# A change to a kernel

A Trainium2 kernel in raw Bass. Each change is traced through the code before it is run; then its result is given, and at the end why.

## The inputs

The reference program's inputs, by name, type and shape:

~~~text
x: float32 [32, 56, 128]
ctx_768: float32 [32, 1500, 96]
g_xattn: float32 [1]
g_ffn: float32 [1]
L0_xattn_Wq: float32 [128, 128]
L0_xattn_bq: float32 [128]
L0_xattn_Wk: float32 [96, 128]
L0_xattn_bk: float32 [128]
L0_xattn_Wv: float32 [96, 128]
L0_xattn_bv: float32 [128]
L0_xattn_Wo: float32 [128, 128]
L0_xattn_bo: float32 [128]
L0_ffn_Wg: float32 [128, 8]
L0_ffn_bg: float32 [8]
L0_ffn_W1: float32 [8, 128, 512]
L0_ffn_b1: float32 [8, 512]
L0_ffn_W2: float32 [8, 512, 128]
L0_ffn_b2: float32 [8, 128]
~~~

## The kernel

This version passes the check below. Parts that the changes do not touch are left out, as marked.

~~~python
from contextlib import ExitStack
import concourse.bass as bass
from concourse import mybir
F32 = mybir.dt.float32
F32R = mybir.dt.float32r
ALU = mybir.AluOpType
ACT = mybir.ActivationFunctionType
AX_X = mybir.AxisListType.X
P = 128
def gated_xattn_moe(nc, x, ctx, g_xattn, g_ffn, Wq, bq, Wk, bk, Wv, bv, Wo, bo,
                    Wg, bg, W1, b1, W2, b2, out):
    B, NQ, D = x.shape
    _, NK, KD = ctx.shape
    HEADS = 16
    HD = D // HEADS
    SCALE = float(HD) ** -0.5
    LN_EPS, GATE_EPS = 1e-5, 1e-12
    KT = 12
    KP = NK // KT
    HQ = HEADS * NQ
    HALF = HQ // 2
    SIDE = P // 2
    CR = KD + 1
    GT = 4
    NG = KT // GT
    CK = GT * KP
    MT = HQ // P
    MN = MT * NG
    PAIRS = HEADS // 2
    PQ = 2 * NQ
    VW = 32
    J, R = 4, 2
    TOK = B * NQ
    TT = TOK // P
    NE, HID = W1.shape[0], W1.shape[2]
    SL = HID // P
# ... lines 37 to 42 stand in the diff
    with ExitStack() as stack:
        def sb(name, shape, dt=F32):
            return stack.enter_context(nc.sbuf_tensor(name, shape, dt))
        def psum(name, shape):
            return stack.enter_context(nc.psum_tensor(name, shape, F32))
        def sem(name):
            return stack.enter_context(nc.semaphore(name))
        x1_dram = nc.dram_tensor("x1_scratch", [TOK, D], F32, kind="Internal").ap()
        scores_ps = psum("scores_ps", [P, 2, 2, 512])
        prep_ps = psum("prep_ps", [P, 2, 512])
        pv_ps = psum("pv_ps", [P, 512])
        misc_ps = psum("misc_ps", [P, 512])
        ident = sb("ident", [P, P])
        head_mask = sb("head_mask", [P, HEADS])
        side_mask = sb("side_mask", [P, HEADS // 2])
        minus_half = sb("minus_half", [NQ, 1])
        ln_eps_c = sb("ln_eps_c", [NQ, 1])
# ... lines 60 to 70 stand in the diff
        bo_b = sb("bo_b", [NQ, D])
        bo_gated = sb("bo_gated", [NQ, D])
        wg = sb("wg", [P, NE])
        wg_h = sb("wg_h", [P, NE], F32R)
# ... lines 75 to 79 left out
        w2 = sb("w2", [P, NU, D])
        b2_r = sb("b2_r", [2 * NE, D])
        b2_h = sb("b2_h", [2 * NE, D], F32R)
        b2_l = sb("b2_l", [2 * NE, D], F32R)
# ... lines 84 to 92 stand in the diff
        q_h = [sb(f"q_h{k}", [P, HEADS, NQ], F32R) for k in range(2)]
        q_lh = [sb(f"q_lh{k}", [P, 2, HEADS // 2, NQ], F32R) for k in range(2)]
        q_full = sb("q_full", [P, NQ])
        q_round = sb("q_round", [P, NQ], F32R)
        q_pair = sb("q_pair", [P, 2, NQ])
        val_all = sb("val_all", [P, 2, KT, PAIRS, VW])
        val = [val_all[0:KP, k] for k in range(2)]
        prob = [sb(f"prob{k}", [KP, HQ]) for k in range(2)]
        x_res = [sb(f"x_res{k}", [NQ, D]) for k in range(2)]
        x_bo = [sb(f"x_bo{k}", [NQ, D]) for k in range(2)]
        x1 = [sb(f"x1_{k}", [NQ, D]) for k in range(2)]
        xn = sb("xn", [NQ, D])
# ... lines 105 to 109 left out
        xn2 = sb("xn2", [NQ, D])
        part_max = sb("part_max", [P, MT, NG])
        neg_max = sb("neg_max", [P, MT])
        acc = sb("acc", [P, R, 2, NQ])
        den_inv = sb("den_inv", [NQ, HEADS])
        heads = sb("heads", [NQ, D])
# ... lines 116 to 135 left out
        early_loaded = sem("early_loaded")
# ... lines 137 to 147 left out
        weights_split = sem("weights_split")
        bo_ready = sem("bo_ready")
        b1_transposed = sem("b1_transposed")
# ... lines 151 to 154 left out
        ln_done = [sem(f"ln{n}_done") for n in (1, 2)]
        xn_transposed = sem("xn_transposed")
        xnT_copied = sem("xnT_copied")
        q_projected = sem("q_projected")
        q_copied = sem("q_copied")
        q_rounded = sem("q_rounded")
        q_split = sem("q_split")
# ... lines 162 to 169 stand in the diff
        k_copied = sem("k_copied")
# ... lines 171 to 179 stand in the diff
        exp_done = sem("exp_done")
        pv_done = sem("pv_done")
        acc_copied = sem("acc_copied")
# ... lines 183 to 192 left out
        x2_l_ready = sem("x2_l_ready")
# ... lines 194 to 223 left out
        def is_first(b):
            return isinstance(b, int) and b == 0
        def uses(b, k):
            return 16 * (b // 2) + 16 if isinstance(b, int) else 8 * (b - k) + 16
        block = stack.enter_context(nc.Block())
        @block.sync
        def _(sp):
            for b in range(2):
                sp.dma_start(x_res[b][:], x[b]).then_inc(x_res_loaded[b], 16)
                sp.dma_start(nat[b][:, :, 0:KD], ctx_v[b]).then_inc(nat_loaded[b], 16)
            def load_ctx(b, k):
# ... lines 235 to 245 stand in the diff
            def load_x(b, k):
                sp.wait_ge(x_bo_ready, b - 1)
                sp.wait_ge(ln_done[0], b - 1)
                sp.dma_start(x_res[k][:], x[b]).then_inc(x_res_loaded[k], 16)
            def main(b, k, ahead, more):
# ... lines 251 to 253 left out
                if ahead >= 1:
                    copy_keys(c, m)
                if not is_first(b):
# ... lines 257 to 264 stand in the diff
            sp.dma_start(w2[:], W2.rearrange("e (s p) d -> p (e s) d", p=P)).then_inc(w_loaded, 16)
            with sp.Fori(0, (B - 4) // 2) as i:
                main(2 * i + 1, 1, 2, True)
# ... lines 268 to 271 left out
            for k in range(2):
                sp.wait_ge(x1_stored[k], 16 * (B // 2))
            sp.dma_start(tok[:], x1_tok).then_inc(x1_loaded, 16)
            for n in range(4):
                sp.wait_ge(y_ready, n + 1)
                tiles = slice(4 * n, min(4 * n + 4, TT))
                sp.dma_start(out_tok[:, tiles], tok[:, tiles]).then_inc(out_stored, 16)
            sp.wait_ge(out_stored, 64)
        @block.gpsimd
        def _(pool):
            nc.gpsimd.memset(ident[:], 0.0).then_inc(blanks_ready, 1)
            for k in range(2):
                nc.gpsimd.memset(nat[k][:, :, KD:CR], 1.0).then_inc(ones_ready, 1)
# ... lines 285 to 294 left out
            nc.gpsimd.affine_select(out=head_mask[:], in_=head_mask[:], compare_op=ALU.is_ge, fill=0.0,
                                    base=0, pattern=[[-HD, HEADS]], channel_multiplier=1).then_inc(consts_ready, 1)
# ... lines 297 to 301 left out
            nc.gpsimd.affine_select(out=head_mask[:], in_=head_mask[:], compare_op=ALU.is_ge, fill=0.0,
                                    base=HD - 1, pattern=[[HD, HEADS]], channel_multiplier=-1).then_inc(consts_ready, 1)
# ... lines 304 to 316 left out
            def diagonals(b, k):
                pool.wait_ge(q_copied, b + 1)
# ... lines 319 to 324 left out
                for n in range(2):
                    last = nc.gpsimd.tensor_tensor(
                        out=q_lh[k][:, n],
                        in0=q_pair[:, n:n + 1, :].to_broadcast([P, HEADS // 2, NQ]),
                        in1=side_mask[:].rearrange("p (h a) -> p h a", a=1).to_broadcast([P, HEADS // 2, NQ]),
                        op=ALU.mult)
                last.then_inc(q_lh_ready, 1)
            def residual_bias(b, k, first):
                pool.wait_ge(x_res_loaded[k], uses(b, k))
                if not first:
                    pool.wait_ge(x1_ready, b - 1)
                    pool.wait_ge(x1_stored[k], uses(b, k) - 16)
                nc.gpsimd.tensor_tensor(out=x_bo[k][:], in0=x_res[k][:], in1=bo_gated[:],
# ... lines 338 to 341 left out
            for n, rows in ((0, slice(SIDE, P)), (1, slice(0, SIDE))):
                for k in range(2):
                    nc.gpsimd.memset(key_h1[k][n][rows].bitcast(F32), 1.0).then_inc(ones_ready, 1)
# ... lines 345 to 347 left out
            pool.wait_ge(ones_ready, 8)
            root(0, 2)
            pool.wait_ge(bo_ready, 1)
# ... lines 351 to 356 stand in the diff
                if ahead >= 1:
                    residual_bias(b + 1, 1 - k, is_first(b))
                if ahead >= 2:
# ... lines 360 to 362 left out
            pool.wait_ge(scored, KT * B)
            pool.wait_ge(w_loaded, 32)
            for e in range(NE):
                nc.gpsimd.tensor_copy(w1_h[:, e], w1[:, e]).then_inc(w1_h_ready, 1)
                pool.wait_ge(w1_h_ready, e + 1)
                nc.gpsimd.tensor_tensor(out=w1_l[:, e], in0=w1[:, e], in1=w1_h[:, e].bitcast(F32),
                                        op=ALU.subtract).then_inc(w1_split, 1)
        @block.scalar
        def _(act):
            H0, H1 = slice(0, SIDE), slice(SIDE, P)
            for dst, src in ((wk_rows[0:KD, :], Wk), (wk_rows[KD:CR, :], row(bk)),
                             (wq[:, 0, :], Wq), (wq[:, 1, H0], Wq[:, H1]), (wq[:, 1, H1], Wq[:, H0]),
                             (bq_c[:, 0:1], column(bq)), (bq_c[H0, 1:2], column(bq)[H1]), (bq_c[H1, 1:2], column(bq)[H0]),
                             (wv_rows[0:KD, :], Wv), (wv_rows[KD:CR, :], row(bv)),
                             (gate_in[:, 0:1], row(g_xattn).to_broadcast([P, 1])),
                             (gate_in[:, 1:2], row(g_ffn).to_broadcast([P, 1])),
                             (bo_b[:], row(bo).to_broadcast([NQ, D]))):
                act.dma_start(dst, src).then_inc(early_loaded, 16)
            for dst, src in ((wo[:], Wo), (wg[:], Wg), (bg_b[:], row(bg).to_broadcast([P, NE])),
# ... lines 382 to 396 stand in the diff
            def copy_xnT(b):
                act.wait_ge(xn_transposed, b + 1)
                nc.scalar.activation(xnT[:], misc_ps[:, 0:NQ], ACT.Copy).then_inc(xnT_copied, 1)
            def copy_q(b):
                act.wait_ge(q_projected, b + 1)
                if not is_first(b):
                    act.wait_ge(q_lh_ready, b)
                nc.scalar.activation(q_pair[:], misc_ps[:, P + NQ:P + 2 * NQ].rearrange("p (a q) -> p a q", a=1)
# ... lines 405 to 415 stand in the diff
                                     misc_ps[0:KP, :].rearrange("k (t p d) -> k t p d", t=GT, d=2 * HD),
                                     ACT.Copy).then_inc(val_copied, 1)
            def finish_acc(b):
                act.wait_ge(pv_done, KT * b + KT)
                nc.scalar.activation(acc[:].rearrange("p r a q -> p (r a q)"), pv_ps[:, 0:R * PQ],
                                     ACT.Copy).then_inc(acc_copied, 1)
            def finish_heads(b):
                act.wait_ge(heads_transposed, b + 1)
                nc.scalar.activation(headsT[:], misc_ps[:, 0:NQ], ACT.Copy).then_inc(headsT_copied, 1)
            def tokens_high(b):
                act.wait_ge(x2_transposed, b + 1)
# ... lines 427 to 450 stand in the diff
                        act.wait_ge(pv_done, KT * b + t - 1)
                    nc.scalar.activation(prob[t % 2][:].rearrange("p (n q) -> p n q", n=2),
                                         scores_ps[0:KP, t % 2, :, 0:HALF], ACT.Exp,
# ... lines 454 to 481 stand in the diff
            tokens_high(B - 1)
            act.wait_ge(gate_step, 3)
            nc.scalar.activation(lexp[:], logit[:], ACT.Exp).then_inc(gate_exp, 1)
            with act.Fori(0, CH) as n:
                for u in range(NU):
# ... lines 487 to 489 left out
                    nc.scalar.activation(gelu[:, u % 3, :], scores_ps[:, (u % 4) // 2, u % 2, 0:HALF], ACT.Gelu,
                                         bias=b1_c[:, u:u + 1]).then_inc(gelu_done, 1)
                act.wait_ge(summed, NU * n + NU)
                nc.scalar.activation(sumT[:, bass.ds(n * HALF, HALF)], pv_ps[:, 0:HALF],
                                     ACT.Copy).then_inc(sum_copied, 1)
        @block.vector
        def _(dve):
            H0, H1 = slice(0, SIDE), slice(SIDE, P)
            def norm_stats(n, src, b):
                nc.vector.bn_stats(stats[n][:], src).then_inc(ln_stats[n], 1)
                dve.wait_ge(ln_stats[n], b + 1)
            def norm_var(n):
                nc.vector.bn_aggr(mean_var[n][:], stats[n][:]).then_inc(ln_var[n], 1)
            def norm_apply(n, dst, src, b):
# ... lines 504 to 522 stand in the diff
                dve.wait_ge(q_rounded, b + 1)
                nc.vector.tensor_tensor(q_pair[H0, 0, :], q_full[H0], q_round[H0].bitcast(F32), ALU.subtract)
                nc.vector.tensor_tensor(q_pair[H1, 1, :], q_full[H1], q_round[H1].bitcast(F32), ALU.subtract
                                        ).then_inc(q_split, 1)
            def reduce_chunk(b, n):
                dve.wait_ge(max_scored, MN * b + n + 1)
                nc.vector.reduce_max(part_max[:, n // NG, n % NG:n % NG + 1], prep_ps[:, n % 2, 0:CK],
                                     AX_X).then_inc(max_reduced, 1)
# ... lines 531 to 541 stand in the diff
                nc.vector.reciprocal(den_inv[:].rearrange("q (n a) -> q n a", a=1),
                                     misc_ps[0:NQ, :].rearrange("q (n w) -> q n w", w=VW)[:, :, 2 * HD:2 * HD + 1]
                                     ).then_inc(den_ready, 1)
# ... lines 545 to 552 left out
            def residual(b, k):
                dve.wait_ge(projected, b + 1)
                dve.wait_ge(x_bo_ready, b + 1)
                nc.vector.scalar_tensor_tensor(out=x1[k][:], in0=misc_ps[0:NQ, 0:D], scalar=gate_tanh[0:NQ, 0:1],
# ... lines 557 to 559 left out
            def tokens_low(b):
                dve.wait_ge(x2_h_ready, b + 1)
                cols = bass.ds(b * NQ, NQ)
                nc.vector.tensor_tensor(x2_l[:, cols], misc_ps[:, 0:NQ], x2_h[:, cols].bitcast(F32), ALU.subtract
                                        ).then_inc(x2_l_ready, 1)
            def load_stats(b, k):
                dve.wait_ge(x_res_loaded[k], uses(b, k))
                norm_stats(0, x_res[k][:], b)
# ... lines 568 to 614 stand in the diff
                        if t == 5:
                            residual(b - 1, m)
                            if ahead == 0:
# ... lines 618 to 644 stand in the diff
            norm_var(1)
            norm_apply(1, xn2[:], x1[1][:], B - 1)
            tokens_low(B - 1)
# ... lines 648 to 655 left out
            step(nc.vector.tensor_tensor(logit[:], misc_ps[:, 0:TT * NE].rearrange("p (t e) -> p t e", e=NE),
# ... lines 657 to 659 left out
            step(nc.vector.tensor_tensor(logit[:], logit[:], over_experts(lmax[:]), ALU.subtract))
# ... lines 661 to 682 left out
            step(nc.vector.tensor_tensor(gate_hl[:, :, NE:2 * NE], gates[:], gate_hl[:, :, 0:NE].bitcast(F32),
                                         ALU.subtract))
            for n in range(4):
                w = min(4, TT - 4 * n) * P
                dve.wait_ge(gates_transposed, n + 1)
                nc.vector.tensor_copy(gT2[:, 512 * n:512 * n + w], prep_ps[0:2 * NE, n % 2, 0:w]
                                      ).then_inc(gates_copied, 1)
            with dve.Fori(0, CH) as n:
                for u in range(NU):
# ... lines 692 to 696 left out
                    nc.vector.tensor_tensor(gated[:, u % 3, :], prep_ps[:, (u // SL) % 2, 0:HALF], gelu[:, u % 3, :],
                                            ALU.mult).then_inc(gated_done, 1)
            dve.wait_ge(x1_loaded, 16)
            for n in range(4):
                dve.wait_ge(y_transposed, n + 1)
                w = min(4, TT - 4 * n)
                tiles = tok[:, 4 * n:4 * n + w, :].rearrange("p t d -> p (t d)")
                nc.vector.scalar_tensor_tensor(out=tiles, in0=scores_ps[:, n // 2, n % 2, 0:w * P],
                                               scalar=gate_tanh[:, 1:2], in1=tiles,
                                               op0=ALU.mult, op1=ALU.add).then_inc(y_ready, 1)
# ... lines 707 to 721 stand in the diff
                last.then_inc(ctx_transposed, 1)
            def transpose_xn(b):
                nc.tensor.transpose(misc_ps[:, 0:NQ], xn[:], ident[0:NQ, 0:NQ]).then_inc(xn_transposed, 1)
            def project_q(b):
                pe.wait_ge(xnT_copied, 1 if is_first(b) else b + 2)
                for n in range(2):
                    last = mm(misc_ps[:, P + n * NQ:P + (n + 1) * NQ], wq[:, n, :], xnT[:], start=True, stop=True)
# ... lines 729 to 755 stand in the diff
                    pe.wait_ge(q_h_ready, b + 1)
                    pe.wait_ge(k_l_ready, NG * b + 2)
                elif n == 1:
                    pe.wait_ge(k_l_ready, NG * b + 3)
                else:
                    pe.wait_ge(max_reduced, MN * b + n - 1)
                g = n % NG
                mm(prep_ps[:, n % 2, 0:CK], q_h[k][:].rearrange("p h q -> p (h q)")[:, n // NG * P:(n // NG + 1) * P],
# ... lines 764 to 782 stand in the diff
                mm(o, key_hl[k][n][:, t, :], q_lh[k][:, n].rearrange("p h q -> p (h q)"), start=True, stop=False)
                last = mm(o, key_h1[k][n][:, t, :],
                          q_h[k][:].rearrange("p h q -> p (h q)")[:, n * HALF:(n + 1) * HALF],
                          start=False, stop=True)
                if n == 1:
                    last.then_inc(scored, 1)
            def value_tile(b, k, t, first):
                pe.wait_ge(exp_done, KT * b + t + 1)
                if t == 0:
                    pe.wait_ge(val_copied, NG * b + NG)
                    if not first:
                        pe.wait_ge(acc_copied, b)
                for r in range(R):
                    for j in range(J):
                        p = J * r + j
                        last = mm(pv_ps[VW * j:VW * j + VW, r * PQ:(r + 1) * PQ], val[k][:, t, p, :],
                                  prob[t % 2][:, p * PQ:(p + 1) * PQ], start=(t == 0 and r == 0), stop=(t == KT - 1),
                                  skip_group_check=True)
                last.then_inc(pv_done, 1)
            def transpose_acc(b):
                for r in range(R):
                    for a in range(2):
                        n = 2 * r + a
                        last = nc.tensor.transpose(misc_ps[0:NQ, n * P:(n + 1) * P], acc[:, r, a, :], ident[:])
                last.then_inc(acc_transposed, 1)
            def transpose_heads(b):
                nc.tensor.transpose(misc_ps[:, 0:NQ], heads[:], ident[0:NQ, 0:NQ]).then_inc(heads_transposed, 1)
            def project(b):
                pe.wait_ge(headsT_copied, b + 1)
                mm(misc_ps[0:NQ, 0:D], headsT[:], wo[:], start=True, stop=True).then_inc(projected, 1)
            def transpose_x2(b):
                nc.tensor.transpose(misc_ps[:, 0:NQ], xn2[:], ident[0:NQ, 0:NQ]).then_inc(x2_transposed, 1)
            pe.wait_ge(consts_ready, 1)
# ... lines 816 to 878 stand in the diff
                        if t == 2:
                            transpose_acc(b - 1)
                        if t == 3:
# ... lines 882 to 902 stand in the diff
            pe.wait_ge(x2_l_ready, B - 1)
            transpose_acc(B - 1)
            pe.wait_ge(heads_ready, B)
            transpose_heads(B - 1)
            project(B - 1)
# ... lines 908 to 914 stand in the diff
                mm(o, x2_h[:, t * P:(t + 1) * P], wg_l[:], start=False, stop=False)
                last = mm(o, x2_l[:, t * P:(t + 1) * P], wg_h[:], start=False, stop=True)
            last.then_inc(logits_done, 1)
            pe.wait_ge(gate_step, GATE_STEPS)
            for n in range(4):
# ... lines 920 to 922 left out
                for t in range(4 * n, 4 * n + w):
                    last = nc.tensor.transpose(prep_ps[0:2 * NE, n % 2, (t % 4) * P:(t % 4 + 1) * P],
                                               gate_hl[:, t, :].bitcast(F32), ident[:])
                last.then_inc(gates_transposed, 1)
# ... lines 927 to 929 left out
            with pe.Fori(0, CH) as n:
                tokens = bass.ds(n * HALF, HALF)
                def hidden(u):
                    e, s = u // SL, u % SL
                    o = scores_ps[:, (u % 4) // 2, u % 2, 0:HALF]
                    wh = w1_h[:, e, s * P:(s + 1) * P]
                    mm(o, wh, x2_h[:, tokens], start=True, stop=False)
                    mm(o, wh, x2_l[:, tokens], start=False, stop=False)
# ... lines 938 to 963 left out
            for n in range(4):
                pe.wait_ge(sum_copied, min(4, (4 * n + 4) * P // HALF + 1))
                w = min(4, TT - 4 * n)
                for t in range(4 * n, 4 * n + w):
                    last = nc.tensor.transpose(scores_ps[:, n // 2, n % 2, (t % 4) * P:(t % 4 + 1) * P],
                                               sumT[:, t * P:(t + 1) * P], ident[:])
                last.then_inc(y_transposed, 1)
# ... lines 971 to 990 left out
~~~

## The check

Each version is built for the chip and then run in the instruction-level simulator with its race detector on. The run must end, and the outputs must be finite and agree with the reference within bounds. A version can fail by a data race, a semaphore race, a deadlock, NaN or inf, wrong values, a read of memory that it has not written, or a refusal by the build. The simulator fills memory that was never written with NaN and refuses most reads of bytes that still belong to an earlier tile.

## Change 1, to the kernel above

~~~diff
--- before.py
+++ after.py
@@ -37,6 +37,7 @@
     NU = NE * SL
     CH = TOK // HALF
     TOP = 2
+    VALUE_STEPS = (0, 5, 6)
     GATE_STEPS = 19
     EARLY_LOADS, LATE_LOADS = 13, 6
     assert KT * KP == NK and MT * P == HQ and TT * P == TOK and CH * HALF == TOK and D == P
@@ -60,11 +61,7 @@
         wq = sb("wq", [P, 2, D])
         bq_c = sb("bq_c", [P, 2])
         wk_rows = sb("wk_rows", [CR, D])
-        wk_h = sb("wk_h", [CR, D], F32R)
-        wk_l = sb("wk_l", [CR, D], F32R)
         wv_rows = sb("wv_rows", [CR, D])
-        wv_h = sb("wv_h", [CR, D], F32R)
-        wv_l = sb("wv_l", [CR, D], F32R)
         wo = sb("wo", [P, D])
         gate_in = sb("gate_in", [P, 2])
         gate_tanh = sb("gate_tanh", [P, 2])
@@ -84,9 +81,10 @@
         lower = sb("lower", [P, NE, NE])
         expert_pick = sb("expert_pick", [2 * NE, NE, P], F32R)
         nat = [sb(f"nat{k}", [KP, KT, CR]) for k in range(2)]
-        ctx_h = sb("ctx_h", [CR, KT, KP], F32R)
-        ctx_l = sb("ctx_l", [CR, KT, KP], F32R)
+        ctxT = sb("ctxT", [CR, KT, KP])
         key_h = sb("key_h", [P, KT, KP], F32R)
+        key_l = sb("key_l", [P, KT, KP], F32R)
+        maxT = sb("maxT", [MT, P], F32R)
         keys = sb("keys", [P, 2, 2, 2, KT, KP], F32R)
         key_hl = [[keys[:, k, 0, n] for n in range(2)] for k in range(2)]
         key_h1 = [[keys[:, k, 1, n] for n in range(2)] for k in range(2)]
@@ -162,8 +160,7 @@
         q_h_ready = sem("q_h_ready")
         q_lh_ready = sem("q_lh_ready")
         ctx_transposed = sem("ctx_transposed")
-        ctx_h_ready = sem("ctx_h_ready")
-        ctx_l_ready = sem("ctx_l_ready")
+        ctx_copied = sem("ctx_copied")
         k_projected = sem("k_projected")
         k_h_ready = sem("k_h_ready")
         k_l_ready = sem("k_l_ready")
@@ -171,9 +168,9 @@
         max_scored = sem("max_scored")
         max_reduced = sem("max_reduced")
         neg_max_ready = sem("neg_max_ready")
-        max_row_done = sem("max_row_done")
-        max_row_half0 = sem("max_row_half0")
-        max_row_half1 = sem("max_row_half1")
+        max_transposed = sem("max_transposed")
+        maxT_ready = sem("maxT_ready")
+        max_placed = sem("max_placed")
         val_done = sem("val_done")
         val_copied = sem("val_copied")
         scored = sem("scored")
@@ -235,11 +232,26 @@
                 sp.wait_ge(ctx_transposed, NG * b - NG)
                 sp.dma_start(nat[k][:, :, 0:KD], ctx_v[b]).then_inc(nat_loaded[k], 16)
             def copy_keys(b, k):
-                sp.wait_ge(k_h_ready, NG * b + NG)
-                for n, rows in ((0, slice(0, SIDE)), (1, slice(SIDE, P))):
-                    sp.dma_start(keys[rows, k, :, n].bitcast(F32),
-                                 key_h[rows].bitcast(F32).rearrange("p (a t) n -> p a t n", a=1)
+                sp.wait_ge(k_l_ready, NG * b + NG)
+                if not (isinstance(b, int) and b < 2):
+                    sp.wait_ge(scored, KT * b - KT)
+                halves = (slice(0, SIDE), slice(SIDE, P))
+                for n in range(2):
+                    sp.dma_start(keys[halves[n], k, :, n].bitcast(F32),
+                                 key_h[halves[n]].bitcast(F32).rearrange("p (a t) n -> p a t n", a=1)
                                  .to_broadcast([SIDE, 2, KT, KP])).then_inc(k_copied, 16)
+                    sp.dma_start(key_hl[k][n][halves[1 - n]].bitcast(F32), key_l[halves[n]].bitcast(F32)
+                                 ).then_inc(k_copied, 16)
+            def place_max(b, k):
+                sp.wait_ge(maxT_ready, b + 1)
+                q = q_h[k][:].bitcast(F32).rearrange("p h q -> p (h q)")
+                m = maxT[:].bitcast(F32)
+                full, rest = divmod(HALF, P)
+                for dst, src in ((q[SIDE:SIDE + 1, 0:full * P], m[0:full, :]),
+                                 (q[SIDE:SIDE + 1, full * P:HALF], m[full:full + 1, 0:rest]),
+                                 (q[0:1, HALF:(full + 1) * P], m[full:full + 1, rest:P]),
+                                 (q[0:1, (full + 1) * P:HQ], m[full + 1:MT, :])):
+                    sp.dma_start(dst, src).then_inc(max_placed, 16)
             def store(b, k):
                 sp.wait_ge(x1_ready, b + 1)
                 sp.dma_start(x1_b[b], x1[k][:]).then_inc(x1_stored[k], 16)
@@ -257,8 +269,11 @@
                     store(b - 1, m)
                 if more:
                     load_x(b + 3, m)
+                if ahead >= 1:
+                    place_max(c, m)
             load_ctx(2, 0)
             copy_keys(0, 0)
+            place_max(0, 0)
             load_x(2, 0)
             main(0, 0, 2, True)
             sp.dma_start(w1[:], W1.rearrange("e d h -> d e h")).then_inc(w_loaded, 16)
@@ -351,6 +366,8 @@
             residual_bias(0, 0, True)
             def main(b, k, ahead):
                 if ahead >= 1:
+                    if not is_first(b):
+                        pool.wait_ge(scored, KT * b)
                     diagonals(b + 1, 1 - k)
                 if not is_first(b):
                     root(1, b)
@@ -382,15 +399,15 @@
                              (b1_rows[:], b1.rearrange("e (s p) -> (e s) p", p=P)),
                              (b2_r[0:NE, :], b2), (b2_r[NE:2 * NE, :], b2)):
                 act.dma_start(dst, src).then_inc(late_loaded, 16)
-            def ctx_high(b, g):
+            def copy_ctx(b, g):
                 act.wait_ge(ctx_transposed, NG * b + g + 1)
-                nc.scalar.activation(ctx_h[:, GT * g:GT * g + GT, :],
+                nc.scalar.activation(ctxT[:, GT * g:GT * g + GT, :],
                                      prep_ps[0:CR, g % 2, 0:CK].rearrange("c (t p) -> c t p", p=KP),
-                                     ACT.Copy).then_inc(ctx_h_ready, 1)
-            def key_high(b, g, first):
+                                     ACT.Copy).then_inc(ctx_copied, 1)
+            def key_high(b, g):
                 act.wait_ge(k_projected, NG * b + g + 1)
-                if g == 0 and not first:
-                    act.wait_ge(k_copied, 32 * b)
+                if g == 0 and not is_first(b):
+                    act.wait_ge(k_copied, 64 * b)
                 src = prep_ps[:, 1 - g % 2, 0:CK].rearrange("c (t p) -> c t p", p=KP)
                 tiles = slice(GT * g, GT * g + GT)
                 nc.scalar.activation(key_h[:, tiles], src, ACT.Copy).then_inc(k_h_ready, 1)
@@ -405,11 +422,9 @@
                                      .to_broadcast([P, 2, NQ]), ACT.Identity, bias=bq_c[:, 1:2])
                 nc.scalar.activation(q_full[:], misc_ps[:, P:P + NQ], ACT.Identity, bias=bq_c[:, 0:1]
                                      ).then_inc(q_copied, 1)
-            def copy_row(b, k):
-                act.wait_ge(max_row_done, b + 1)
-                nc.scalar.activation(q_h[k][SIDE:SIDE + 1, 0:HEADS // 2, :],
-                                     prep_ps[0:1, 0, 0:HALF].rearrange("a (h q) -> a h q", q=NQ),
-                                     ACT.Copy).then_inc(max_row_half0, 1)
+            def copy_max(b):
+                act.wait_ge(max_transposed, b + 1)
+                nc.scalar.activation(maxT[:], misc_ps[0:MT, P:2 * P], ACT.Copy).then_inc(maxT_ready, 1)
             def values(b, k, g):
                 act.wait_ge(val_done, NG * b + g + 1)
                 nc.scalar.activation(val[k][:, GT * g:GT * g + GT, :, 0:2 * HD],
@@ -427,24 +442,28 @@
                 nc.scalar.activation(x2_h[:, bass.ds(b * NQ, NQ)], misc_ps[:, 0:NQ], ACT.Copy
                                      ).then_inc(x2_h_ready, 1)
             copy_xnT(0)
+            copy_ctx(0, 0)
+            copy_ctx(0, 1)
             act.wait_ge(early_loaded, EARLY_LOADS * 16)
-            ctx_high(0, 0)
-            ctx_high(0, 1)
             copy_q(0)
-            ctx_high(0, 2)
+            copy_ctx(0, 2)
             for g in range(NG):
-                key_high(0, g, True)
+                key_high(0, g)
             nc.scalar.activation(gate_tanh[:], gate_in[:], ACT.Tanh).then_inc(tanh_ready, 1)
             for g in range(NG):
                 values(0, 0, g)
             act.wait_ge(b1_transposed, 1)
             nc.scalar.activation(b1_c[:], misc_ps[:, 0:NU], ACT.Copy).then_inc(xnT_copied, 1)
-            copy_row(0, 0)
+            copy_max(0)
             for g in range(NG):
-                ctx_high(1, g)
+                copy_ctx(1, g)
             copy_xnT(1)
+            key_high(1, 0)
+            key_high(1, 1)
+            copy_q(1)
+            key_high(1, 2)
             def main(b, k, ahead):
-                c, m, first = b + 1, 1 - k, is_first(b)
+                c, d, m, first = b + 1, b + 2, 1 - k, is_first(b)
                 for t in range(KT):
                     act.wait_ge(scored, KT * b + t + 1)
                     if not (first and t < 2):
@@ -454,28 +473,28 @@
                                          scale=SCALE).then_inc(exp_done, 1)
                     if t == 0 and not first:
                         finish_acc(b - 1)
-                    if ahead >= 1:
-                        if t == 0:
-                            key_high(c, 0, False)
-                            copy_q(c)
-                            key_high(c, 1, False)
-                        if t == 1:
-                            key_high(c, 2, False)
                     if t == 3 and not first:
                         finish_heads(b - 1)
-                    if ahead >= 1 and 5 <= t <= 7:
-                        values(c, m, t - 5)
-                    if t == 8 and not first:
+                    if ahead >= 1 and t in VALUE_STEPS:
+                        values(c, m, VALUE_STEPS.index(t))
+                    if ahead >= 2:
+                        if t == 8:
+                            copy_ctx(d, 0)
+                            copy_ctx(d, 1)
+                    if ahead >= 1 and t == 8:
+                        copy_max(c)
+                    if ahead >= 2 and t == 9:
+                        copy_ctx(d, 2)
+                    if t == 9 and not first:
                         tokens_high(b - 1)
-                    if ahead >= 1 and t == 9:
-                        copy_row(c, m)
                     if ahead >= 2:
                         if t == 10:
-                            ctx_high(b + 2, 0)
-                            ctx_high(b + 2, 1)
+                            key_high(d, 0)
+                            key_high(d, 1)
+                            copy_xnT(d)
                         if t == 11:
-                            ctx_high(b + 2, 2)
-                            copy_xnT(b + 2)
+                            key_high(d, 2)
+                            copy_q(d)
             batches(act, main)
             finish_acc(B - 1)
             finish_heads(B - 1)
@@ -504,19 +523,11 @@
                 dve.wait_ge(ln_rstd[n], b + 1)
                 nc.vector.tensor_scalar(dst, src, mean_var[n][:, 0:1], rstd[n][:], ALU.subtract, ALU.mult
                                         ).then_inc(ln_done[n], 1)
-            def ctx_low(b, g):
-                dve.wait_ge(ctx_h_ready, NG * b + g + 1)
-                nc.vector.tensor_tensor(ctx_l[:, GT * g:GT * g + GT, :],
-                                        prep_ps[0:CR, g % 2, 0:CK].rearrange("c (t p) -> c t p", p=KP),
-                                        ctx_h[:, GT * g:GT * g + GT, :].bitcast(F32),
-                                        ALU.subtract).then_inc(ctx_l_ready, 1)
-            def key_low(b, k, g):
+            def key_low(b, g):
                 dve.wait_ge(k_h_ready, NG * b + g + 1)
-                src = prep_ps[:, 1 - g % 2, 0:CK].rearrange("c (t p) -> c t p", p=KP)
                 tiles = slice(GT * g, GT * g + GT)
-                nc.vector.tensor_tensor(key_hl[k][0][H1, tiles], src[H0], key_h[H0, tiles].bitcast(F32), ALU.subtract)
-                nc.vector.tensor_tensor(key_hl[k][1][H0, tiles], src[H1], key_h[H1, tiles].bitcast(F32), ALU.subtract
-                                        ).then_inc(k_l_ready, 1)
+                nc.vector.tensor_tensor(key_l[:, tiles], prep_ps[:, 1 - g % 2, 0:CK].rearrange("c (t p) -> c t p", p=KP),
+                                        key_h[:, tiles].bitcast(F32), ALU.subtract).then_inc(k_l_ready, 1)
             def split_q(b):
                 dve.wait_ge(q_copied, b + 1)
                 nc.vector.tensor_copy(q_round[:], q_full[:]).then_inc(q_rounded, 1)
@@ -531,11 +542,6 @@
             def negate_max(b):
                 dve.wait_ge(max_reduced, MN * (b + 1))
                 nc.vector.tensor_reduce(neg_max[:], part_max[:], AX_X, ALU.max, negate=True).then_inc(neg_max_ready, 1)
-            def copy_row(b, k):
-                dve.wait_ge(max_row_done, b + 1)
-                nc.vector.tensor_copy(q_h[k][0:1, HEADS // 2:, :],
-                                      prep_ps[0:1, 1, 0:HALF].rearrange("a (h q) -> a h q", q=NQ)
-                                      ).then_inc(max_row_half1, 1)
             def normalise(b):
                 v = misc_ps[0:NQ, :].rearrange("q (r a j w) -> q r a j w", r=R, a=2, j=J)
                 dve.wait_ge(acc_transposed, b + 1)
@@ -568,47 +574,33 @@
             load_stats(0, 0)
             norm_var(0)
             norm_apply(0, xn[:], x_res[0][:], 0)
-            dve.wait_ge(early_loaded, EARLY_LOADS * 16)
-            for n, (h, v) in enumerate(((wk_h, wk_rows), (wv_h, wv_rows))):
-                nc.vector.tensor_copy(h[:], v[:]).then_inc(weights_split, 1)
-            dve.wait_ge(weights_split, 2)
-            for l, v, h in ((wk_l, wk_rows, wk_h), (wv_l, wv_rows, wv_h)):
-                nc.vector.tensor_tensor(l[:], v[:], h[:].bitcast(F32), ALU.subtract).then_inc(weights_split, 1)
-            ctx_low(0, 0)
-            ctx_low(0, 1)
             split_q(0)
-            ctx_low(0, 2)
             for g in range(NG):
-                key_low(0, 0, g)
+                key_low(0, g)
+            load_stats(1, 1)
+            norm_var(0)
+            norm_apply(0, xn[:], x_res[1][:], 1)
             for n in range(MN):
                 reduce_chunk(0, n)
             negate_max(0)
-            load_stats(1, 1)
-            norm_var(0)
-            norm_apply(0, xn[:], x_res[1][:], 1)
             dve.wait_ge(tanh_ready, 1)
+            dve.wait_ge(early_loaded, EARLY_LOADS * 16)
             nc.vector.tensor_scalar(bo_gated[:], bo_b[:], gate_tanh[0:NQ, 0:1], None, ALU.mult).then_inc(bo_ready, 1)
-            copy_row(0, 0)
-            for g in range(NG):
-                ctx_low(1, g)
+            key_low(1, 0)
+            key_low(1, 1)
+            key_low(1, 2)
+            split_q(1)
             dve.wait_ge(late_loaded, LATE_LOADS * 16)
             nc.vector.tensor_copy(expert_pick[:], sumT[0:2 * NE, 0:NE * P].rearrange("g (e p) -> g e p", e=NE)
                                   ).then_inc(weights_split, 1)
             nc.vector.tensor_copy(wg_h[:], wg[:]).then_inc(weights_split, 1)
             nc.vector.tensor_copy(b2_h[:], b2_r[:]).then_inc(weights_split, 1)
-            dve.wait_ge(weights_split, 7)
+            dve.wait_ge(weights_split, 3)
             nc.vector.tensor_tensor(wg_l[:], wg[:], wg_h[:].bitcast(F32), ALU.subtract).then_inc(weights_split, 1)
             nc.vector.tensor_tensor(b2_l[:], b2_r[:], b2_h[:].bitcast(F32), ALU.subtract).then_inc(weights_split, 1)
             def main(b, k, ahead):
-                c, m, first = b + 1, 1 - k, is_first(b)
+                c, d, m, first = b + 1, b + 2, 1 - k, is_first(b)
                 for t in range(KT):
-                    if ahead >= 1:
-                        if t == 0:
-                            key_low(c, m, 0)
-                            split_q(c)
-                            key_low(c, m, 1)
-                        if t == 1:
-                            key_low(c, m, 2)
                     if not first:
                         if t == 3:
                             normalise(b - 1)
@@ -618,27 +610,27 @@
                                 norm_var(1)
                         if t == 7:
                             norm_apply(1, xn2[:], x1[m][:], b - 1)
-                    if ahead >= 1 and 2 <= t <= 8:
+                    if ahead >= 1 and 1 <= t <= 7:
                         for n in range(NG):
-                            reduce_chunk(c, NG * (t - 2) + n)
+                            reduce_chunk(c, NG * (t - 1) + n)
                             if t == 5 and n == 0 and not first:
                                 norm_var(1)
-                    if ahead >= 1 and t == 8:
+                    if ahead >= 1 and t == 7:
                         negate_max(c)
+                    if ahead >= 2 and t == 8:
+                        load_stats(d, k)
                     if not first and t == 9:
                         tokens_low(b - 1)
-                    if ahead >= 2 and t == 9:
-                        load_stats(b + 2, k)
-                    if ahead >= 1 and t == 9:
-                        copy_row(c, m)
                     if ahead >= 2:
+                        if t == 9:
+                            norm_var(0)
+                            norm_apply(0, xn[:], x_res[k][:], d)
                         if t == 10:
-                            norm_var(0)
-                            ctx_low(b + 2, 0)
-                            norm_apply(0, xn[:], x_res[k][:], b + 2)
-                            ctx_low(b + 2, 1)
+                            key_low(d, 0)
+                            key_low(d, 1)
                         if t == 11:
-                            ctx_low(b + 2, 2)
+                            key_low(d, 2)
+                            split_q(d)
             batches(dve, main)
             normalise(B - 1)
             residual(B - 1, 1)
@@ -707,15 +699,13 @@
         @block.tensor
         def _(pe):
             mm = nc.tensor.matmul
-            def ctx_transpose(b, k, g, first):
+            def ctx_transpose(b, k, g):
                 if g == 0:
                     pe.wait_ge(nat_loaded[k], uses(b, k))
-                    if not first:
-                        pe.wait_ge(max_row_half0, b)
-                if g == 1 and not first:
-                    pe.wait_ge(max_row_half1, b)
+                    if not is_first(b):
+                        pe.wait_ge(max_reduced, MN * b)
                 if g == 2:
-                    pe.wait_ge(ctx_l_ready, NG * b + 1)
+                    pe.wait_ge(ctx_copied, NG * b + 1)
                 for t in range(GT):
                     last = nc.tensor.transpose(prep_ps[0:CR, g % 2, t * KP:(t + 1) * KP],
                                                nat[k][:, GT * g + t, :], ident[0:KP, 0:KP])
@@ -729,27 +719,25 @@
                 last.then_inc(q_projected, 1)
             def project_keys(b, g):
                 if g == 0:
-                    pe.wait_ge(ctx_l_ready, NG * b + 2)
+                    pe.wait_ge(ctx_copied, NG * b + 2)
                 elif g == 1:
-                    pe.wait_ge(ctx_l_ready, NG * b + 3)
+                    pe.wait_ge(ctx_copied, NG * b + 3)
                 else:
                     pe.wait_ge(k_l_ready, NG * b + 1)
-                o = prep_ps[:, 1 - g % 2, 0:CK]
-                high, low = (v[:, GT * g:GT * g + GT, :] for v in (ctx_h, ctx_l))
-                mm(o, wk_h[:], high, start=True, stop=False)
-                mm(o, wk_l[:], high, start=False, stop=False)
-                mm(o, wk_h[:], low, start=False, stop=True).then_inc(k_projected, 1)
-            def make_values(b, g, first):
+                mm(prep_ps[:, 1 - g % 2, 0:CK], wk_rows[:], ctxT[:, GT * g:GT * g + GT, :],
+                   start=True, stop=True).then_inc(k_projected, 1)
+            def make_values(b, g):
                 if g == 0:
-                    if not first:
+                    pe.wait_ge(q_copied, b + 1)
+                elif g == 1:
+                    if not (isinstance(b, int) and b < 2):
                         pe.wait_ge(x1_ready, b - 1)
+                    pe.wait_ge(val_copied, NG * b + g)
                 else:
                     pe.wait_ge(val_copied, NG * b + g)
                 for t in range(GT):
-                    o = misc_ps[0:KP, t * D:(t + 1) * D]
-                    mm(o, ctx_h[:, GT * g + t, :], wv_h[:], start=True, stop=False)
-                    mm(o, ctx_h[:, GT * g + t, :], wv_l[:], start=False, stop=False)
-                    last = mm(o, ctx_l[:, GT * g + t, :], wv_h[:], start=False, stop=True)
+                    last = mm(misc_ps[0:KP, t * D:(t + 1) * D], ctxT[:, GT * g + t, :], wv_rows[:],
+                              start=True, stop=True)
                 last.then_inc(val_done, 1)
             def max_chunk(b, k, n):
                 if n == 0:
@@ -764,19 +752,12 @@
                    key_h[:, GT * g:GT * g + GT, :], start=True, stop=True).then_inc(max_scored, 1)
             def max_row(b):
                 pe.wait_ge(neg_max_ready, b + 1)
-                for j in range(MT):
-                    for lo, hi in (((0, P),) if j != MT // 2 else ((0, SIDE), (SIDE, P))):
-                        half, col = divmod(j * P + lo, HALF)
-                        last = nc.tensor.transpose(prep_ps[0:1, half, col:col + hi - lo],
-                                                   neg_max[lo:hi, j:j + 1], ident[lo:hi, lo:hi])
-                last.then_inc(max_row_done, 1)
+                nc.tensor.transpose(misc_ps[0:MT, P:2 * P], neg_max[:], ident[:]).then_inc(max_transposed, 1)
             def score_half(b, k, t, n, first):
                 if t == 0 and n == 0:
-                    pe.wait_ge(k_copied, 32 * b + 32)
+                    pe.wait_ge(k_copied, 64 * b + 64)
                     pe.wait_ge(q_lh_ready, b + 1)
-                    pe.wait_ge(max_row_half0, b + 1)
-                if t == 0 and n == 1:
-                    pe.wait_ge(max_row_half1, b + 1)
+                    pe.wait_ge(max_placed, 64 * b + 64)
                 if n == 0 and not (first and t < 2):
                     pe.wait_ge(exp_done, KT * b + t - 1)
                 o = scores_ps[0:KP, t % 2, n, 0:HALF]
@@ -816,63 +797,68 @@
             pe.wait_ge(ln_done[0], 1)
             transpose_xn(0)
             pe.wait_ge(ones_ready, 2)
-            ctx_transpose(0, 0, 0, True)
-            ctx_transpose(0, 0, 1, True)
+            ctx_transpose(0, 0, 0)
+            ctx_transpose(0, 0, 1)
             pe.wait_ge(early_loaded, EARLY_LOADS * 16)
             project_q(0)
-            ctx_transpose(0, 0, 2, True)
-            pe.wait_ge(weights_split, 4)
+            ctx_transpose(0, 0, 2)
             for g in range(NG):
                 project_keys(0, g)
-            pe.wait_ge(q_copied, 1)
             for n in range(MN):
                 if n < NG:
-                    make_values(0, n, True)
+                    make_values(0, n)
                 max_chunk(0, 0, n)
             pe.wait_ge(late_loaded, LATE_LOADS * 16)
             pe.wait_ge(val_copied, NG)
             nc.tensor.transpose(misc_ps[:, 0:NU], b1_rows[:], ident[0:NU, 0:NU]).then_inc(b1_transposed, 1)
+            pe.wait_ge(xnT_copied, 2)
             max_row(0)
+            for g in range(NG):
+                ctx_transpose(1, 1, g)
+            pe.wait_ge(ln_done[0], 2)
+            pe.wait_ge(maxT_ready, 1)
+            transpose_xn(1)
+            project_keys(1, 0)
+            project_keys(1, 1)
+            project_q(1)
+            project_keys(1, 2)
             pe.wait_ge(ones_ready, 8)
-            for g in range(NG):
-                ctx_transpose(1, 1, g, False)
-                if g == 1:
-                    pe.wait_ge(xnT_copied, 2)
-                    pe.wait_ge(ln_done[0], 2)
-            transpose_xn(1)
             def main(b, k, ahead):
-                c, m, first = b + 1, 1 - k, is_first(b)
+                c, d, m, first = b + 1, b + 2, 1 - k, is_first(b)
                 for t in range(KT):
-                    maxima = ahead >= 1 and 2 <= t <= 8
+                    maxima = ahead >= 1 and 1 <= t <= 7
                     if t == 0 and not first:
                         value_tile(b - 1, m, KT - 1, False)
                     score_half(b, k, t, 0, first)
                     if maxima:
-                        max_chunk(c, m, NG * (t - 2))
+                        max_chunk(c, m, NG * (t - 1))
                     score_half(b, k, t, 1, first)
                     if maxima:
-                        max_chunk(c, m, NG * (t - 2) + 1)
-                    if ahead >= 1 and t == 0:
-                        project_keys(c, 0)
-                        project_q(c)
-                        project_keys(c, 1)
-                    if ahead >= 1 and t == 1:
-                        project_keys(c, 2)
+                        max_chunk(c, m, NG * (t - 1) + 1)
+                    if ahead >= 2 and t == 10:
+                        project_keys(d, 0)
                     if not first:
                         if t == 2:
                             pe.wait_ge(acc_copied, b)
                             if ahead >= 1:
-                                pe.wait_ge(q_copied, c + 1)
+                                pe.wait_ge(val_copied, NG * c + 1)
+                            else:
+                                pe.wait_ge(x2_l_ready, b - 1)
                         if t == 3:
                             pe.wait_ge(heads_ready, b)
-                        if t == 8:
+                        if t == 9:
                             pe.wait_ge(ln_done[1], b)
                             if ahead >= 1:
-                                pe.wait_ge(val_copied, NG * c + NG)
-                        if t == 11:
+                                pe.wait_ge(maxT_ready, c + 1)
+                    if ahead >= 1 and t == 8:
+                        pe.wait_ge(val_copied, NG * c + NG)
+                        pe.wait_ge(neg_max_ready, c + 1)
+                    if ahead >= 2 and t == 10:
+                        pe.wait_ge(ln_done[0], d + 1)
+                        if first:
+                            pe.wait_ge(maxT_ready, c + 1)
+                        else:
                             pe.wait_ge(x2_l_ready, b)
-                    if ahead >= 2 and t == 11:
-                        pe.wait_ge(ln_done[0], b + 3)
                     if t >= 1:
                         value_tile(b, k, t - 1, first)
                     if not first:
@@ -882,21 +868,26 @@
                             transpose_heads(b - 1)
                         if t == 4:
                             project(b - 1)
-                        if t == 8:
+                        if t == 9:
                             transpose_x2(b - 1)
-                    if ahead >= 1 and 5 <= t <= 7:
-                        make_values(c, t - 5, first)
+                    if ahead >= 1 and t in VALUE_STEPS:
+                        make_values(c, VALUE_STEPS.index(t))
                     if maxima:
-                        max_chunk(c, m, NG * (t - 2) + 2)
-                    if ahead >= 1 and t == 9:
+                        max_chunk(c, m, NG * (t - 1) + 2)
+                    if ahead >= 1 and t == 8:
                         max_row(c)
                     if ahead >= 2:
+                        if t == 8:
+                            ctx_transpose(d, k, 0)
+                            ctx_transpose(d, k, 1)
+                        if t == 9:
+                            ctx_transpose(d, k, 2)
                         if t == 10:
-                            ctx_transpose(b + 2, k, 0, False)
-                            ctx_transpose(b + 2, k, 1, False)
+                            transpose_xn(d)
+                            project_keys(d, 1)
                         if t == 11:
-                            ctx_transpose(b + 2, k, 2, False)
-                            transpose_xn(b + 2)
+                            project_q(d)
+                            project_keys(d, 2)
             batches(pe, main)
             value_tile(B - 1, 1, KT - 1, False)
             pe.wait_ge(acc_copied, B)
@@ -908,7 +899,7 @@
             pe.wait_ge(ln_done[1], B)
             transpose_x2(B - 1)
             pe.wait_ge(x2_l_ready, B)
-            pe.wait_ge(weights_split, 9)
+            pe.wait_ge(weights_split, 5)
             for t in range(TT):
                 o = misc_ps[:, t * NE:(t + 1) * NE]
                 mm(o, x2_h[:, t * P:(t + 1) * P], wg_h[:], start=True, stop=False)
~~~

### Trace

1. The diff, in order.
 - `VALUE_STEPS` is added. `wk_h/l`, `wv_h/l`, `ctx_h/l` go; `ctxT` (F32), `key_l`, `maxT` arrive.
 - Semaphores: `ctx_copied`, `max_transposed`, `maxT_ready`, `max_placed` replace the old ones.
 - SP: `copy_keys` has four DMAs and new waits; `place_max` writes `q_h` rows by DMA.
 - Pool: wait on `scored` before `diagonals`.
 - ACT: `copy_ctx`, `copy_max`; keys and q of batch b+2 move to t=10, 11.
 - DVE: `key_low` writes `key_l`; maxima move to t=1..7; `weights_split` counts change.
 - PE: plain fp32 projections, one max transpose into `misc_ps`, new order of `prep_ps` and `misc_ps` uses.

2. Sizes. The DVE loop covers 7 steps of NG=3 chunks, so MN=21 and MT=7. HQ=896, NQ=56, HALF=448. In `place_max`, `divmod(448, 128)` gives full=3, rest=64. The pieces are row 64 columns 0:384 from m[0:3], 384:448 from m[3,0:64]; row 0 columns 448:512 from m[3,64:128], 512:896 from m[4:7]. Together they cover 448+448 in query order, as `neg_max[p, j]` holds query 128j+p. The first and last have shapes [1,384] against [3,128], equal in element count. Whether the builder takes unequal shapes is not shown, and stays a residual risk. Partition is dim 0 on both SBUF sides, which is the form the Trainium skill demands.

3. Could the row overwrite come before the maxima that need zero rows? `maxT_ready` follows `max_row`, which waits `neg_max_ready`, after all 21 reductions. Scores wait `max_placed, 64 * b + 64`, all four DMAs. Batches cannot mix: `max_row(c)` is issued after that wait on PE, so `maxT` is rewritten only after the earlier DMAs read it.

4. `q_h[1-k]` is refilled by `diagonals(b+1)`, now in main b. The last reader is score b-1. `pool.wait_ge(scored, KT * b)` covers all of b-1, including its `q_lh` reads. For b=0 the buffer is new. `copy_q(d)` waits `q_lh_ready, d`, so `q_pair` and `q_full` are free only after batch c's diagonals, which Pool does in main b. No circle: those diagonals need `q_copied` c+1, from main b-1.

5. Keys. For c, `copy_keys` waits `k_l_ready, 3c+3` and `scored, 12c-12`, that is scores through c-2, the last user of that parity. For c=0, 1 the slots are fresh. Four DMAs give 64, matching `64 * b + 64`. `key_high(d, 0)` waits `64 * d`, all copies through c, before `key_h` changes; `key_low(d)` follows `k_h_ready`, so `key_l` is protected too. Low halves go from `key_l[halves[n]]` to the opposite half of `key_hl[k][n]`, the same placement as the removed DVE writes. The ones of `key_h1` lie on the other half from the high copy and are not touched.

6. `prep_ps` banks in main b. Chunks of c end at t=7 with chunk 20. `ctx_transpose(d, 0)` waits `max_reduced, 21*d`, which is all chunks through c, and covers both banks. Group 2 in bank 0 waits `ctx_copied` 3d+1. `project_keys(d,0)` in bank 1 waits 3d+2; group 1 in bank 0 waits 3d+3; group 2 in bank 1 waits `k_l_ready` 3d+1. The unchanged chunk waits 3d+2 (bank 0) and 3d+3 (bank 1) follow. ACT reads each key bank before DVE does, through `k_h_ready`. No two engines meet in a bank.

7. `ctxT` reuse. `copy_ctx(d,2)` at t=9 overwrites what `make_values(c, 2)` read at t=6. Its `ctx_transposed` comes from a later PE instruction, and the Trainium skill states that matmuls complete in program order. Closed.

8. `misc_ps`, main b, middle trip. t=0: `make_values(c,0)` waits `q_copied` c+1. t=2: `transpose_acc` waits `val_copied` 3c+1. t=5: value group 1 waits `x1_ready, c-1` = b, the residual of b-1 having read the projection. t=6 waits 3c+2. t=8: `max_row` waits 3c+3. t=9: `transpose_x2` waits `maxT_ready` c+1. t=10: `transpose_xn(d)` waits `x2_l_ready` b. t=11: `project_q(d)` waits `xnT_copied` d+2. First trip: the integer test skips `x1_ready` for c=1, and t=10 waits `maxT_ready` instead. Main B-1: t=2 waits `x2_l_ready` B-2, which is the token copy made in main B-2. All uses are serialised.

9. `val[m]` is written at ACT t=0 while `value_tile(b-1, m, 11)` reads it at t=0. That tile precedes `make_values(c,0)` on PE, and the ACT copy waits `val_done`. Closed.

10. Deadlock around t=8..11. PE t=8 needs `neg_max_ready`, made by DVE at t=7. ACT t=8 copies ctx groups 0 and 1, then the max; PE issues `max_row` before those transposes. DVE t=9 needs `x2_h_ready` (ACT t=9) and Pool's root; part of Pool's root calls is left out, but the printed residual wait comes from t=5. ACT t=9 waits ctx group 2, issued at PE t=9 after `transpose_x2`, whose inputs are ready from t=7 and t=8. PE t=10 waits `ln_done` d+1, made at DVE t=9. DVE `key_low(d,0)` at t=10 needs PE's early `project_keys(d,0)` and ACT t=10. PE t=11 then finds `k_l_ready`. SP's `place_max(c)` is last in its main and depends on t=8 only. No cycle.

11. Prologue. PE: b1 transpose, then `xnT_copied, 2` before `max_row(0)`; ACT has the same order with `copy_max(0)`. `project_q(1)` waits 3: xnT(0), b1, xnT(1). `key_high(1,0)` waits 64 from `copy_keys(0,0)`, which SP issues before blocking in `place_max(0,0)`. DVE writes `xn` for batch 1 after `split_q(0)`, whose `q_copied` implies the transpose of the old `xn`. `copy_ctx(0,...)` ahead of `early_loaded` reads no weights; PE and `copy_q` come after their own waits. `weights_split` now has 3 then 5 increments, matching both waits.

12. Values and legality. `wk_rows`, `wv_rows`, `ctxT` are all F32, so the single fp32 products replace the split ones. `maxT` is F32R written by ACT, so the rows copied into `q_h` are already rounded. Space falls: four [CR, D] tiles leave, `maxT` adds 512 bytes, `key_l` replaces one context tile.

13. Forecast: nothing certain is found. The riskiest new access is the DMA into `q_h` rows 64 and 0, ordered by `maxT_ready` before and `max_placed, 64 * b + 64` after. The remaining doubt is the unequal DMA shapes. A pass is expected.

Verdict before the run: it passes the check (chance of passing: 77 in 100).

### Result

The version passed the check.

## Why change 1 passed

A near version failed with a data race:

~~~text
PsumBankConflict: PSUM bank conflict (core 0): PE WRITE(misc_ps) and the earlier Activation READ(misc_ps) both use PSUM bank 7, partitions 0-31, and nothing orders them: the earlier instruction is Activation instruction #33 and engine PE is only synchronized with Activation instructions through #32.
Prior Instruction I-474 : ACT Activation wait:S[b1_transposed]>=1 out=[dt.float32@b1_c_set:[[32, 128], [1, 32]]] in=[dt.float32@misc_ps_set:[[512, 128], [1, 32]], 0, 1, 0] func=ActivationFunctionType.Copy  update:S[xnT_copied]++1
[cut]
~~~

From that version to this one:

~~~diff
--- before.py
+++ after.py
@@ -812,4 +812,5 @@
             pe.wait_ge(val_copied, NG)
             nc.tensor.transpose(misc_ps[:, 0:NU], b1_rows[:], ident[0:NU, 0:NU]).then_inc(b1_transposed, 1)
+            pe.wait_ge(xnT_copied, 2)
             max_row(0)
             for g in range(NG):
@@ -842,4 +843,6 @@
                             if ahead >= 1:
                                 pe.wait_ge(val_copied, NG * c + 1)
+                            else:
+                                pe.wait_ge(x2_l_ready, b - 1)
                         if t == 3:
                             pe.wait_ge(heads_ready, b)
~~~

The easiest place to break was the move of `max_row` into `misc_ps`. In the prologue ACT copies `misc_ps[:, 0:NU]` into `b1_c`, with 32 columns in the message, and PE then writes `misc_ps[0:MT, P:2 * P]`. The columns differ. The Trainium skill nevertheless states that two engines may not access one bank and 32-partition quadrant at once, and the message names that pair of accesses on bank 7, partitions 0-31.

`max_row`'s own wait, `neg_max_ready`, comes from DVE and says nothing of that ACT copy. `pe.wait_ge(xnT_copied, 2)` does: the first increment is `copy_xnT(0)`, the second the `b1_c` copy itself. The near version lacked that line and failed with exactly I-474, the copy that updates `xnT_copied`. The PE writer is cut from the message; it is likely `max_row(0)`, because the next `misc_ps` write, `transpose_xn(1)`, already waits `maxT_ready, 1`. The old kernel kept its max row in `prep_ps` and waited `xnT_copied, 2` before `transpose_xn(1)`.

The other differing line, `pe.wait_ge(x2_l_ready, b - 1)`, orders `transpose_acc` in the last batch after `tokens_low(B - 3)`. Its absence alone was not run.

On a chip. No chip run of this version is shown, and a pass in the simulator leaves that open.

The trace in hindsight. Step 11 decided it with "b1 transpose, then `xnT_copied, 2` before `max_row(0)`", and step 8 closed the last batch through `x2_l_ready` B-2.

Step 10: "depends on `t=8` only" is false. `place_max(c)` also queues on SP behind the waits of `copy_keys`, `store` and `load_x`; the printed ones are met by events no later than that, so the finding stands.

Step 10 rested partly on left-out Pool and SP lines. The pass settles, for the build, the doubt in steps 2 and 13 over [1,384] against [3,128] in a DMA.

To carry over. When an intermediate moves to another PSUM bank, list the last reader of that bank on every engine, in the prologue and the last batch as well as the loop, and find the wait that orders each, even where the columns are disjoint.
